# A change to a kernel

A Trainium2 kernel in Tile. Each change is traced through the code before it is run; then its result is given, and at the end why.

## The inputs

From the reference program:

~~~python
kernel_name = 'mk_flamingo_gated_d2_seqx_r4_3807a4'
~~~

The reference program's inputs, by name, type and shape:

~~~text
x: float32 [16, 256, 256]
ctx_1024: float32 [16, 256, 256]
g_xattn: float32 [2]
g_ffn: float32 [2]
L0_xattn_Wq: float32 [256, 256]
L0_xattn_bq: float32 [256]
L0_xattn_Wk: float32 [256, 256]
L0_xattn_bk: float32 [256]
L0_xattn_Wv: float32 [256, 256]
L0_xattn_bv: float32 [256]
L0_xattn_Wo: float32 [256, 256]
L0_xattn_bo: float32 [256]
L0_ffn_gate_w: float32 [8, 256]
L0_ffn_w1: float32 [8, 256, 896]
L0_ffn_w2: float32 [8, 896, 256]
L0_ffn_w3: float32 [8, 256, 896]
L1_xattn_Wq: float32 [256, 256]
L1_xattn_bq: float32 [256]
L1_xattn_Wk: float32 [256, 256]
L1_xattn_bk: float32 [256]
L1_xattn_Wv: float32 [256, 256]
L1_xattn_bv: float32 [256]
L1_xattn_Wo: float32 [256, 256]
L1_xattn_bo: float32 [256]
L1_ffn_router_weight: float32 [16, 256]
L1_ffn_e_bias: float32 [16]
L1_ffn_gate_w: float32 [16, 128, 256]
L1_ffn_up_w: float32 [16, 128, 256]
L1_ffn_down_w: float32 [16, 256, 128]
L1_ffn_sh_gate_w: float32 [256, 256]
L1_ffn_sh_up_w: float32 [256, 256]
L1_ffn_sh_down_w: float32 [256, 256]
~~~

## The kernel

This version passes the check below. Parts that the changes do not touch are left out, as marked.

~~~python
import math
from contextlib import ExitStack
import concourse.bass as bass
import concourse.tile as tile
from concourse import mybir
from concourse.masks import make_identity
from concourse._compat import with_exitstack
F32 = mybir.dt.float32
F16 = mybir.dt.float16
BF16 = mybir.dt.bfloat16
I32 = mybir.dt.int32
U32 = mybir.dt.uint32
AF = mybir.ActivationFunctionType
ALU = mybir.AluOpType
AX = mybir.AxisListType
PSUM = bass.MemoryType.PSUM
DRAM = bass.MemoryType.DRAM
P = 128
B, S, D = 16, 256, 256
NH, DH = 16, 16
NT = B * S // P
E0, F0, CAP = 8, 896, 80
FC = F0 // P
CR = 256
NC0 = B * CAP // CR
T0 = 4 * B * P
E1, I1 = 16, 128
K1, NG = 4, 4
PG = 256
ND = 1
GB = (8, B - ND - 8)
NPA = tuple(4 * g + 16 for g in GB)
NPG = sum(NPA)
SEGE = (1, 3, 5, 7, 9, 11, 13, 14)
WS = 64.0
EPS = 1e-5
TCK = dict(schedule_with_timeline_sim=True)
HP = 300
PB = (2, 1, 2, 2, 1)
EX, EX2 = 3, 2
WA, WB, WE = 0.5, 1.0, 0.5
SEG = 2
NB = 3
NV = 3
NX = 7
M0 = 9
MQ = 33
SH0 = 27
SHQ = 2
PL = (1, 1)
LA = 3
NX16 = 4
PX = 4
F1 = (4, 4, 5, 5, 6, 6, 7, 7, 8, 12, 13, 13, 14, 14, 15, 15, 16, 16, 17, 18)
PGQ = 12
PGE, PGL = 1, 4
W0 = 19
SHD = 8
LOE = 1
CBM = 1
HPE, HPO = 1, 1500
LP = (0, 2, 1)
AQ = 0
CXB = 2
WBB = 5
DNF = ((0.3, 1.0), (0.0, 0.6))
LT = 27
class Net:
    def __init__(self, ctx, tc, t):
        self.ctx, self.tc, self.nc, self.t = ctx, tc, tc.nc, t
        nc = self.nc
        self.cp = ctx.enter_context(tc.tile_pool(name="cp", bufs=1))
        self.dp = ctx.enter_context(tc.tile_pool(name="dp", bufs=1, space=DRAM))
        cp = self.cp
        self.ident = cp.tile([P, P], F32, tag="ident", name="ident")
        make_identity(nc, self.ident)
        self.identh = cp.tile([P, P], F16, tag="identh", name="identh")
        nc.vector.tensor_copy(self.identh, self.ident)
        self.negh = cp.tile([P, 8], F32, tag="negh", name="negh")
        nc.vector.memset(self.negh, -0.5)
        graw = cp.tile([P, 4], F32, tag="graw", name="graw")
        nc.sync.dma_start(graw, t["g"])
        self.tg = cp.tile([P, 4], F32, tag="tg", name="tg")
        nc.scalar.activation(self.tg, graw, AF.Tanh)
        self.tgw = cp.tile([P, 4], F32, tag="tgw", name="tgw")
        nc.vector.tensor_scalar(self.tgw, self.tg, 1.0 / WS, None, ALU.mult)
        self.x1q, self.scq = [], []
        self.X, self.crs, self.env, self.st, self.cnt = {}, {}, {}, {}, {}
        self.sx, self.late = None, False
    def tl(self, tag, shape, dt, name, bufs=1, sxb=1):
        n = self.cnt[tag] = self.cnt.get(tag, -1) + 1
        if self.sx is not None and n % 2:
            return self.sx.tile(shape, dt, tag=tag, name=name, bufs=sxb)
        return (self.pp if tag == "PT" else self.sp).tile(shape, dt, tag=tag, name=name, bufs=bufs)
    def dma(self, out, in_):
        return self.nc.sync.dma_start(out, in_)
    def dmaa(self, out, in_):
        return (self.nc.scalar if AQ else self.nc.sync).dma_start(out, in_)
    def rowsof(self, ap, b):
        return ap[b * S : b * S + S].rearrange("(t p) d -> p t d", p=P)
    def load_x(self, b, src, pool=None, tag="X", bufs=None):
        x = (pool or self.xp).tile([P, 2, D], F32, tag=tag, bufs=bufs or NX, name=f"X_{b}_{src.name if hasattr(src, 'name') else id(src)}")
        self.dma(x, src if len(src.shape) == 3 else self.rowsof(src, b))
        self.X[b] = x
    def fill(self, dst, r0, r1, c=1280):
        for r in range(r0, r1, c):
            n = min(c, r1 - r) // P
            self.dma(dst[r : r + n * P].rearrange("(p c) (a d) -> p (c a) d", p=P, a=2), self.zf.unsqueeze(1).broadcast_to([P, 2 * n, D]))
    def setup_moe(self):
        nc, cp, t = self.nc, self.cp, self.t
        self.tri = cp.tile([P, 2, P], BF16, tag="tri", name="tri")
        nc.vector.memset(self.tri, 1.0)
        nc.gpsimd.affine_select(self.tri[:, 0, :], self.tri[:, 0, :], pattern=[[1, P]], compare_op=ALU.is_ge, fill=0.0, base=0, channel_multiplier=-1)
        self.io8 = cp.tile([P, E0], F32, tag="io8", name="io8")
        nc.gpsimd.iota(self.io8, pattern=[[1, E0]], base=0, channel_multiplier=0, allow_small_or_imprecise_dtypes=True)
        g0 = cp.tile([P, 2, E0], F32, tag="g0", name="g0")
        nc.sync.dma_start(g0, t["gateT"].rearrange("(c p) e -> p c e", p=P))
        self.gT0 = cp.tile([P, 2, 2, E0], F16, tag="gT0", name="gT0")
        nc.scalar.activation(self.gT0[:, 0], g0, AF.Copy, scale=WS)
        nc.vector.scalar_tensor_tensor(self.gT0[:, 1], g0, WS, self.gT0[:, 0], ALU.mult, ALU.subtract)
        self.zb = cp.tile([P, B, 2, 2], F32, tag="zb", name="zb")
        nc.gpsimd.iota(self.zb.rearrange("p b i k -> p (b i k)"), pattern=[[P, 4 * B]], base=0, channel_multiplier=1, allow_small_or_imprecise_dtypes=True)
        self.rows = cp.tile([P, B, 2, 2], I32, tag="rows", name="rows")
        self.rowg = cp.tile([P, B, 2, 2], I32, tag="rowg", name="rowg")
        self.cw = cp.tile([P, B, 2, 2], F32, tag="cw", name="cw")
        self.XS0 = self.dp.tile([T0 + E0 * B * CAP, 2 * D], F16, tag="XS0", name="XS0")
        self.YD = self.dp.tile([P + E0 * B * CAP, D], F32, tag="YD", name="YD")
        self.WD = [[self.dp.tile([P, 6, D], F16, tag=f"WD{e}_{f}", name=f"WD{e}_{f}") for f in range(FC)] for e in range(E0)]
        self.dma(self.YD[:P].rearrange("p (a d) -> p a d", a=2), self.zf.bitcast(F32).unsqueeze(1).broadcast_to([P, 2, P]))
    def setup_moe1(self):
        nc, cp, t = self.nc, self.cp, self.t
        V = nc.vector
        rr = cp.tile([P, 2, E1], F32, tag="rr", name="rr")
        nc.sync.dma_start(rr, t["rwT"].rearrange("(c p) e -> p c e", p=P))
        self.rT = cp.tile([P, 2, 2, E1], F16, tag="rT", name="rT")
        nc.scalar.activation(self.rT[:, 0], rr, AF.Copy, scale=WS)
        V.scalar_tensor_tensor(self.rT[:, 1], rr, WS, self.rT[:, 0], ALU.mult, ALU.subtract)
        self.eb = cp.tile([P, E1], F32, tag="eb", name="eb")
        nc.sync.dma_start(self.eb, t["ebias"])
        self.io16 = cp.tile([P, E1], F32, tag="io16", name="io16")
        nc.gpsimd.iota(self.io16, pattern=[[1, E1]], base=0, channel_multiplier=0, allow_small_or_imprecise_dtypes=True)
        self.pidx = cp.tile([P, 1], F32, tag="pidx", name="pidx")
        nc.gpsimd.iota(self.pidx, pattern=[[1, 1]], base=0, channel_multiplier=1, allow_small_or_imprecise_dtypes=True)
        self.gtie = cp.tile([P, 2, NG, NG], F32, tag="gtie", name="gtie")
        V.memset(self.gtie, 1.0)
        nc.gpsimd.affine_select(self.gtie[:, 0], self.gtie[:, 0], pattern=[[1, NG], [-1, NG]], compare_op=ALU.is_ge, fill=0.0, base=-1, channel_multiplier=0)
        nc.gpsimd.affine_select(self.gtie[:, 1], self.gtie[:, 1], pattern=[[-1, NG], [1, NG]], compare_op=ALU.is_ge, fill=0.0, base=-1, channel_multiplier=0)
        self.cw1 = cp.tile([P, NT, K1], F32, tag="cw1", name="cw1")
        self.rows1 = cp.tile([P, NT, K1], I32, tag="rows1", name="rows1")
        self.pst = cp.tile([P, 4, E1], F32, tag="pst", name="pst")
        V.memset(self.pst, 0.0)
        self.XN1 = self.dp.tile([NT * P, 2 * D], F16, tag="XN1", name="XN1")
        self.XS1 = self.dp.tile([NPG * PG, 2 * D], F16, tag="XS1", name="XS1")
        self.Y1 = self.dp.tile([NPG * PG, D], F32, tag="Y1", name="Y1")
        self.WD1 = self.dp.tile([E1, P, 3, 2, D], F16, tag="WD1", name="WD1")
        self.wd = cp.tile([P, 2 * ND, E1], F32, tag="wd", name="wd")
        self.pid, self.dn, self.todo, self.glus = {}, {}, [], 0
    def setup_dram(self):
        dp = self.dp
        self.DR1 = [dp.tile([2, 3, D, S], F16, tag=f"DR1_{b}", name=f"DR1_{b}") for b in range(B)]
        self.VD1, self.X1D, self.X2D, self.X3D = ([dp.tile([P, 2, D], F32, tag=f"{n}_{b}", name=f"{n}_{b}") for b in range(B)] for n in ("VD1", "X1D", "X2D", "X3D"))
        self.zf = self.cp.tile([P, D], F16, tag="zf", name="zf")
        self.nc.vector.memset(self.zf, 0.0)
    def ln(self, x, nm, n=2):
        nc, sp = self.nc, self.sp
        st = sp.tile([P, n, 6], F32, tag="lnst", name=f"lnst_{nm}")
        mv = sp.tile([P, n, 2], F32, tag="lnmv", name=f"lnmv_{nm}")
# ... lines 168 to 170 left out
        ve = sp.tile([P, n], F32, tag="lnve", name=f"lnve_{nm}")
        nc.vector.tensor_scalar(ve, mv[:, :, 1], EPS, None, ALU.add)
        rs = sp.tile([P, n], F32, tag="lnrs", name=f"lnrs_{nm}")
        nc.gpsimd.tensor_tensor(rs, ve, self.negh[:, :n], ALU.pow)
        xn = sp.tile([P, n, D], F32, tag="lnxn", name=f"lnxn_{nm}")
        for i in range(n):
            nc.vector.tensor_scalar(xn[:, i, :], x[:, i, :], mv[:, i, 0:1], rs[:, i : i + 1], ALU.subtract, ALU.mult)
        return xn
    def losub(self, out, a, b):
        (self.nc.vector if self.late else self.nc.gpsimd).tensor_tensor(out, a, b, ALU.subtract)
    def split16(self, src, tag, nm, bufs=1):
        nc = self.nc
        s16 = self.tl(tag, [P, 2, 2, D], F16, f"{tag}_{nm}", bufs)
        nc.scalar.activation(s16[:, :, 0, :], src, AF.Copy)
        self.losub(s16[:, :, 1, :], src, s16[:, :, 0, :])
        return s16
    def to_t(self, s16, tag, nm, bufs=1):
        dst = self.tl(tag, [P, 4, S], F16, f"{tag}_{nm}", bufs)
        for i in range(2):
            self.nc.sync.dma_start_transpose(dst[:, :, i * P : i * P + P], s16[:, i].rearrange("p h d -> p (h d)"))
        return dst
    def logits(self, pl, xT, w):
        for i in range(2):
            k = 0
            for cc in range(2):
                for a, x in ((0, 0), (1, 0), (0, 1)):
                    self.nc.tensor.matmul(pl[:, i, :], xT[:, 2 * a + cc, i * P : i * P + P], w[:, x, cc, :], start=k == 0, stop=k == 5)
                    k += 1
    def route0(self, b):
        nc, sp, psp = self.nc, self.sp, self.psM
        V = nc.vector
# ... lines 202 to 206 left out
        pl = psp.tile([P, 2, E0], F32, tag="psm", name=f"pl_{nm}")
        self.logits(pl, xT, self.gT0)
        mx = sp.tile([P, 2], F32, tag="rmx", name=f"mx_{nm}")
        V.tensor_reduce(mx, pl, AX.X, ALU.max)
        pe = sp.tile([P, 2, E0], F32, tag="rpe", name=f"pe_{nm}")
        V.tensor_tensor(pe, pl, mx.unsqueeze(2).broadcast_to([P, 2, E0]), ALU.subtract)
        nc.scalar.activation(pe, pe, AF.Exp, scale=1.0 / WS)
        sm = sp.tile([P, 2], F32, tag="rsm", name=f"sm_{nm}")
        V.tensor_reduce(sm, pe, AX.X, ALU.add)
        V.reciprocal(sm, sm)
        V.tensor_tensor(pe, pe, sm.unsqueeze(2).broadcast_to([P, 2, E0]), ALU.mult)
        v8 = sp.tile([P, 2, 8], F32, tag="rv8", name=f"v8_{nm}")
        i8 = sp.tile([P, 2, 8], U32, tag="ri8", name=f"i8_{nm}")
        for i in range(2):
            V.max(v8[:, i, :], pe[:, i, :])
            V.max_index(i8[:, i, :], v8[:, i, :], pe[:, i, :])
        ix = sp.tile([P, 2, 2], F32, tag="rix", name=f"ix_{nm}")
        V.tensor_copy(ix, i8[:, :, :2])
        mk = sp.tile([P, 2, 2, E0], F32, tag="rmk", name=f"mk_{nm}")
        for i in range(2):
            V.tensor_tensor(mk[:, i], self.io8.unsqueeze(1).broadcast_to([P, 2, E0]), ix[:, i, :].unsqueeze(2).broadcast_to([P, 2, E0]), ALU.is_equal)
        mb = sp.tile([P, 2, E0], BF16, tag="rmb", name=f"mb_{nm}")
        V.tensor_tensor(mb, mk[:, :, 0, :], mk[:, :, 1, :], ALU.add)
        yield
        pc = psp.tile([P, 2, E0], F32, tag="psm", name=f"pc_{nm}")
        nc.tensor.matmul(pc[:, 0, :], self.tri[:, 0, :], mb[:, 0, :], start=True, stop=True)
        nc.tensor.matmul(pc[:, 1, :], self.tri[:, 1, :], mb[:, 0, :], start=True, stop=False)
        nc.tensor.matmul(pc[:, 1, :], self.tri[:, 0, :], mb[:, 1, :], start=False, stop=True)
        cnt = sp.tile([P, 2, E0], F32, tag="rcn", name=f"cnt_{nm}")
        V.tensor_copy(cnt, pc)
        kp = sp.tile([P, 2, E0], F32, tag="rkp", name=f"kp_{nm}")
        V.scalar_tensor_tensor(kp, cnt, float(CAP), mb, ALU.is_le, ALU.mult)
        V.tensor_tensor(kp, kp, cnt, ALU.mult)
        pk = sp.tile([P, 2, 2], F32, tag="rpk", name=f"pk_{nm}")
        for i in range(2):
            V.tensor_tensor(mk[:, i], mk[:, i], kp[:, i, :].unsqueeze(1).broadcast_to([P, 2, E0]), ALU.mult)
        V.tensor_reduce(pk, mk, AX.X, ALU.add)
        kk = sp.tile([P, 2, 2], F32, tag="rkk", name=f"kk_{nm}")
        V.tensor_scalar(kk, pk, 0.0, None, ALU.is_gt)
        V.scalar_tensor_tensor(self.cw[:, b], v8[:, :, :2], self.tg[:, 1:2], kk, ALU.mult, ALU.mult)
        c0 = b * CAP // CR
        thr = (c0 + 1) * CR - b * CAP
        V.scalar_tensor_tensor(ix, ix, float(CR), pk, ALU.mult, ALU.add)
        if thr < CAP:
            V.tensor_scalar(pk, pk, float(thr), float((E0 - 1) * CR), ALU.is_gt, ALU.mult)
            V.tensor_tensor(ix, ix, pk, ALU.add)
        V.scalar_tensor_tensor(ix, ix, float(T0 + b * CAP + c0 * (E0 - 1) * CR - 1), self.zb[:, b], ALU.add, ALU.subtract)
        V.tensor_tensor(ix, ix, kk, ALU.mult)
        V.tensor_tensor(ix, ix, self.zb[:, b], ALU.add)
        V.tensor_copy(self.rows[:, b], ix)
        V.tensor_scalar(self.rowg[:, b], ix, float(P - T0), self.pidx, ALU.add, ALU.max)
        yield
        for i in range(2):
            for k in range(2):
                self.scq.append((self.XS0, self.rows[:, b, i, k : k + 1], x16[:, i], "scatter0"))
    def drain(self, n):
        for i in range(n):
            if self.scq:
                self.scatter(*self.scq.pop(0))
            yield
    def scatter(self, dst, idx, src, group):
        inst = self.nc.gpsimd.indirect_dma_start(out=dst, out_offset=bass.IndirectOffsetOnAxis(ap=idx, axis=0), in_=src.rearrange("p h d -> p (h d)"), in_offset=None)
        self.tc.declare_no_dep(inst.ins, group=group, reason="scatters write distinct rows")
        self.tc.add_to_no_dep_group(group, inst.ins)
        self.tc.declare_no_dep(inst.ins, group=group.replace("scatter", "load"), reason="blocks are loaded once all of their rows are written")
    def combine0(self, b):
        nc = self.nc
        self.load_x(b, self.X1D[b])
        x = self.X[b]
        n = P + E0 * CR * (((b + 1) * CAP - 1) // CR + 1)
        yield
        for i in range(2):
            for k in range(2):
                g = self.sp.tile([P, D], F32, tag="cg", name=f"cg_{b}_{i}_{k}", bufs=3)
                nc.gpsimd.indirect_dma_start(out=g, out_offset=None, in_=self.YD[:n], in_offset=bass.IndirectOffsetOnAxis(ap=self.rowg[:, b, i, k : k + 1], axis=0))
                nc.vector.scalar_tensor_tensor(x[:, i], g, self.cw[:, b, i, k : k + 1], x[:, i], ALU.mult, ALU.add)
                yield
    def glu(self, pu, hT, sl, silu=False, lo=0):
        nc = self.nc
        if silu:
            nc.scalar.activation(sl, pu[:, 0], AF.Silu, scale=1.0 / WS)
            nc.vector.scalar_tensor_tensor(sl, pu[:, 1], 1.0 / WS, sl, ALU.mult, ALU.mult)
        else:
            nc.scalar.activation(sl, pu[:, 0], AF.Tanh, scale=0.5 / WS)
            nc.vector.scalar_tensor_tensor(sl, sl, 1.0, pu[:, 0], ALU.add, ALU.mult)
            nc.vector.scalar_tensor_tensor(sl, sl, 0.5 / WS / WS, pu[:, 1], ALU.mult, ALU.mult)
        nc.scalar.activation(hT[:, 0], sl, AF.Copy)
        self.glus += 1
        e = nc.vector if lo and self.glus % lo == 0 else nc.gpsimd
        e.tensor_tensor(hT[:, 1], sl, hT[:, 0], ALU.subtract)
    def moe0(self):
        nc, tc, t = self.nc, self.tc, self.t
        V = nc.vector
        with ExitStack() as c:
            sp = c.enter_context(tc.tile_pool(name="m0", bufs=2, side="right", reuse_waits="tile"))
            seq = [(ch, e, f) for ch in range(NC0) for e in range(E0) for f in range(FC)]
            raws, w13, w2, xg = {}, {}, {}, {}
            def load_raw(n):
                if n < E0 * FC:
                    ch, e, f = seq[n]
                    r = sp.tile([P, 3, D], F32, tag="raw", name=f"raw_{n}")
                    for i, k in enumerate(("w1", "w3")):
                        self.dma(r[:, i].rearrange("p (c j) -> p c j", j=P), t[k][e, :, f * P : f * P + P].rearrange("(c p) j -> p c j", p=P))
                    self.dma(r[:, 2], t["w2"][e, f * P : f * P + P, :])
                    raws[n] = r
            def load_w(n):
                if n >= len(seq):
                    return
                ch, e, f = seq[n]
                a = w13[n] = sp.tile([P, 2, 2, D], F16, tag="w13", name=f"w13_{n}", bufs=LA + 2)
                b = w2[n] = sp.tile([P, 2, D], F16, tag="w2", name=f"w2_{n}", bufs=FC + LA + 2)
                wd = self.WD[e][f]
                if ch:
                    self.dma(a.rearrange("p a n d -> p (a n) d"), wd[:, :4])
                    self.dma(b, wd[:, 4:])
                    return
                r = raws.pop(n)
                nc.scalar.activation(a[:, 0], r[:, :2], AF.Copy, scale=WS)
# ... lines 325 to 329 left out
            def load_x(n):
                if n < len(seq) and seq[n][2] == 0:
                    ch, e, f = seq[n]
                    x = xg[ch, e] = sp.tile([P, 4, CR], F16, tag="xg", name=f"xg_{ch}_{e}")
                    r0 = T0 + (ch * E0 + e) * CR
                    i = nc.sync.dma_start_transpose(x, self.XS0[r0 : r0 + CR])
                    tc.add_to_no_dep_group("load0", i.ins)
            def up(n, hT):
                ch, e, f = seq[n]
                w, x = w13.pop(n), xg[ch, e]
                pu = self.psU.tile([P, 2, CR], F32, tag="pu", name=f"pu0_{n}")
                for i in range(2):
                    k = 0
                    for cc in range(2):
                        for a, h in ((0, 0), (0, 1), (1, 0)):
                            nc.tensor.matmul(pu[:, i], w[:, a, i, cc * P : cc * P + P], x[:, 2 * h + cc], start=k == 0, stop=k == 5)
                            k += 1
                sl = sp.tile([P, CR], F32, tag="sl", name=f"sl0_{n}")
                self.glu(pu, hT[:, :, f], sl)
            def down(n0, hT):
                ch, e, f = seq[n0]
                py = self.psY.tile([P, 2, D], F32, tag="pu", name=f"py0_{n0}")
# ... lines 352 to 363 left out
                ys = sp.tile([P, 2, D], F32, tag="ys", name=f"ys0_{n0}")
# ... lines 365 to 375 left out
            for n in range(len(seq) + FC):
                load_raw(n + LA + 2)
                load_w(n + LA)
                if n % FC == 0:
                    load_x(n + FC)
                    hp = hT if n else None
                    if n < len(seq):
                        hT = sp.tile([P, 2, FC, CR], F16, tag="hT", name=f"hT0_{n}")
# ... lines 384 to 390 left out
    def route1(self, b):
# ... lines 392 to 401 left out
        pl = self.psM.tile([P, 2, E1], F32, tag="psm", name=f"pl_{nm}")
        self.logits(pl, xT, self.rT)
        if not self.x1q:
            self.sc1 = sp.tile([P, 2 * SEG, E1], F32, tag="gsc", name=f"sc_{nm}")
# ... lines 406 to 419 left out
    def place1(self, sp, psp, t0, q):
        nc = self.nc
        V = nc.vector
        n = 2 * len(q)
        nm = f"g1_{t0}"
        def tl(shape, tag, dt=F32):
            return sp.tile(shape, dt, tag=f"g{tag}", name=f"{tag}_{nm}", bufs=1)
# ... lines 427 to 489 left out
        pc = psp.tile([P, n + 1, E1], F32, tag="psm", name=f"pc_{nm}")
# ... lines 491 to 499 left out
        need, npn, lo, hi, base, d, u, z = (st[:, i] for i in range(8))
# ... lines 501 to 533 left out
    def make_proj(self, L, idx, tp, after=None):
        nc, t, wp, sp = self.nc, self.t, self.wp, self.sp
        whl = wp.tile([P, 2, len(idx), 2, D], F16, tag=f"whl{L}", name=f"whl{L}")
        raws = {}
        for i in idx:
            raws[i] = tp.tile([P, 2, D], F32, tag=f"wraw{L}{i}", name=f"wraw{L}_{i}")
# ... lines 540 to 542 left out
        bqkv = wp.tile([P, 3, 2], F32, tag=f"bqkv{L}", name=f"bqkv{L}")
# ... lines 544 to 548 left out
        bo = tp.tile([1, D], F32, tag=f"bo{L}", name=f"bo{L}")
        self.dma(bo, t[f"bo{L}"])
        bob = wp.tile([64, D + P], F16, tag=f"bob{L}", name=f"bob{L}")
# ... lines 552 to 554 left out
        pb = self.psM.tile([P, 512], F32, tag="psm", name=f"pb{L}")
# ... lines 556 to 562 left out
    def proj(self, L, ps, wi, xh, xl):
        w = self.env[L][0][wi]
        for oc in range(2):
            n = 0
            for kc in range(2):
                for a, x in ((0, xh), (0, xl), (1, xh)):
                    self.nc.tensor.matmul(ps[:, oc, :], w[:, a, kc, oc * P : oc * P + P], x[:, kc, :], start=n == 0, stop=n == 5)
                    n += 1
            yield
    def split_qk(self, L, ps, wi, dr, nm):
        nc, sp = self.nc, self.sp
        bqkv = self.env[L][1]
        qb = sp.tile([P, 2, S], F32, tag="qb", name=f"qb_{nm}")
# ... lines 576 to 583 left out
        h = sp.tile([P, 2, 2, S], F16, tag="st2", name=f"st2_{nm}")
# ... lines 585 to 589 left out
    def load_ctx(self, b):
        if b < B and b not in self.crs:
            self.crs[b] = self.xp.tile([P, 2, S], F32, tag="cr", name=f"cr_{b}", bufs=2)
            self.dma(self.crs[b], self.t["ctxT"].rearrange("(c p) s -> p c s", p=P)[:, :, b * S : b * S + S])
    def ctx_split(self, b):
        nc = self.nc
        self.load_ctx(b)
        self.load_ctx(b + 1)
        cr = self.crs.pop(b)
        ch = self.sp.tile([P, 2, S], F16, tag="ch", name=f"ch_{b}")
        cl = self.sp.tile([P, 2, S], F16, tag="cl", name=f"cl_{b}")
        nc.scalar.activation(ch, cr, AF.Copy)
        nc.gpsimd.tensor_tensor(cl, cr, ch, ALU.subtract)
        return ch, cl
    def kv(self, L, b, c, dr, VZ):
# ... lines 605 to 607 left out
        pk = self.psM.tile([P, 2, S], F32, tag="psm", name=f"pk{L}_{b}")
        yield from self.proj(L, pk, 1, ch, cl)
        self.split_qk(L, pk, 1, dr, f"k{L}_{b}")
        pv = self.psM.tile([P, 2, S], F32, tag="psm", name=f"pv{L}_{b}")
        for kc in range(2):
# ... lines 613 to 625 left out
    def kv1(self, b):
        yield from self.kv(1, b, self.cst.pop(b), self.DR1[b], None)
    def attn_setup(self):
        nc, tc, t = self.nc, self.tc, self.t
        self.setup_dram()
        self.wp = wp = self.ctx2.enter_context(tc.tile_pool(name="wp", bufs=1))
        self.xp = self.ctx2.enter_context(tc.tile_pool(name="xp", bufs=NX))
        self.sp = self.ctx2.enter_context(tc.tile_pool(name="sp", bufs=2))
        self.pp = self.qx.enter_context(tc.tile_pool(name="pp", bufs=4))
        self.dq = self.ctx2.enter_context(tc.tile_pool(name="dq", bufs=3, space=DRAM))
        self.psT = self.px.enter_context(tc.tile_pool(name="psT", bufs=PB[0], space=PSUM))
        self.psA = self.px.enter_context(tc.tile_pool(name="psA", bufs=PB[1], space=PSUM))
        self.psM = self.px.enter_context(tc.tile_pool(name="psM", bufs=PB[2], space=PSUM))
        with tc.tile_pool(name="tp", bufs=1, side="right", reuse_waits="tile") as tp:
            self.load_x(0, t["x"])
            self.make_proj(0, (1, 0, 2, 3), tp, lambda i: self.load_ctx(0))
            self.rope = wp.tile([P, 3, S], F32, tag="rope", name="rope")
# ... lines 643 to 648 left out
            self.mk = mk = wp.tile([P, 2, P], F32, tag="mk", name="mk")
# ... lines 650 to 653 left out
            self.nmk = nmk = wp.tile([P, 3, P], F32, tag="nmk", name="nmk")
# ... lines 655 to 658 left out
            for i in range(NV):
                vz = self.pp.tile([P, 2, NH, 32], F32, bufs=1, tag=f"vz{i}", name=f"vz_{i}")
# ... lines 661 to 665 left out
            one = tp.tile([2, 8, S], F16, tag="one", name="one")
            nc.gpsimd.memset(one, 1.0)
            for i in range(NB):
                qk = self.pp.tile([113, 2, 8, S], F16, bufs=1, tag=f"qk{i}", name=f"qk_{i}")
# ... lines 670 to 672 left out
    def stage_a(self, L, b, fill):
        nc, sp = self.nc, self.sp
        it = L * B + b
        QK, VZ = self.QKb[it % NB], self.VZb[it % NV]
        dr = self.DR1[b] if L else self.dq.tile([2, 3, D, S], F16, tag="dr", name=f"dr_{b}")
# ... lines 678 to 692 left out
        pq = self.psM.tile([P, 2, S], F32, tag="psm", name=f"pq{L}_{b}")
# ... lines 694 to 700 left out
    def stage_b(self, L, b):
        nc, tc, sp = self.nc, self.tc, self.sp
        QK, VZ = self.st[L * B + b]
        def score(hp, hf, qc, n):
            return QK[64 * hf : 64 * hf + 48, 0, hp, qc * P : qc * P + P], QK[64 * hf : 64 * hf + 48, 1, hp, :n]
        for gr in range(2):
            nm = sp.tile([P, 2, 2, 4], F32, tag="nm", name=f"nm{L}_{b}_{gr}")
            for qc in range(2):
                n = P if L == 1 and qc == 0 else S
                nh = 2 * S // n
                for h2 in range(4 // nh):
                    ss = [self.psE.tile([P, nh, n], F32, tag="pss", name=f"s{L}_{b}_{gr}_{qc}_{h2}_{hf}") for hf in range(2)]
                    for u in range(nh):
                        for hf in range(2):
                            q, k = score(4 * gr + nh * h2 + u, hf, qc, n)
                            nc.tensor.matmul(ss[hf][:, u, :], q, k, start=True, stop=True)
                    for hf in range(2):
                        if L == 0:
                            nc.vector.tensor_reduce(nm[:, qc, hf, nh * h2 : nh * h2 + nh], ss[hf], AX.X, ALU.max, negate=True)
                            continue
                        jk = sp.tile([P, S], BF16, tag="jk", name=f"jk{L}_{b}_{gr}_{qc}_{h2}_{hf}")
                        m = self.nmk[:, 0, :] if qc == 0 else self.nmk[:, 1:3, :].rearrange("p a k -> p (a k)")
                        for u in range(nh):
                            h = nh * h2 + u
                            nc.vector.tensor_tensor_reduce(jk[:, :n], ss[hf][:, u, :], m, 1.0, -3.0e38, ALU.add, ALU.max, nm[:, qc, hf, h : h + 1])
                    yield
            hp = tc.high_priority(offset=HP)
            hp.__enter__()
            m16 = sp.tile([P, 2, 8], F16, tag="m16", name=f"m16{L}_{b}_{gr}")
            nc.vector.tensor_scalar(m16, nm.rearrange("p c f h -> p c (f h)"), -1.0 if L else 1.0, None, ALU.mult)
            pm = self.psM.tile([8, 2, P], F16, tag="psm", name=f"pm{L}_{b}_{gr}")
            for qc in range(2):
                nc.tensor.transpose(pm[:, qc, :], m16[:, qc], self.identh)
            mt = sp.tile([8, S], F16, tag="mt", name=f"mt{L}_{b}_{gr}")
# ... lines 735 to 742 left out
    def stage_c(self, L, b):
        nc, sp = self.nc, self.sp
        QK, VZ = self.st[L * B + b]
        def score(g, j, kc, q0):
            r0 = 64 * (j // 2)
            return QK[r0 : r0 + 49, 1, 2 * g + j % 2, kc * P : kc * P + P], QK[r0 : r0 + 49, 0, 2 * g + j % 2, q0:]
        OT = [None, None]
        PTs = {}
        av = [None]
        def avm(g):
            if g % 2 == 0:
                av[0] = self.psA.tile([P, 2, S], F32, tag="psa", name=f"av{L}_{b}_{g}")
            a = av[0]
            for kc in range(2):
                q0 = P if L == 1 and kc == 1 else 0
                for j in range(4):
                    nc.tensor.matmul(a[32 * j : 32 * j + 32, g % 2, q0:], VZ[:, kc, 8 * (j // 2) + 2 * g + j % 2, :], PTs[g, kc][:, j, q0:], start=kc == 0, stop=kc == 1)
                yield
            if g % 2 == 1:
                o = OT[g // 2] = self.tl("OT", [P, 2, S], F32, f"OT{L}_{b}_{g}", 3)
                nc.scalar.activation(o, a, AF.Copy)
        for g in range(4):
            for kc in range(2):
                PT = PTs[g, kc] = self.tl("PT", [P, 4, S], F32, f"PT{L}_{b}_{g}_{kc}", 4, PX)
                q0 = kc * P if L else 0
                nh = 2
                ss = [self.psT.tile([P, nh, S - q0], F32, tag="pss", name=f"t{L}_{b}_{g}_{kc}_{i}") for i in range(4 // nh)]
                for j in (0, 2, 1, 3):
                    k, q = score(g, j, kc, q0)
                    nc.tensor.matmul(ss[j // nh][:, j % nh, :], k, q, start=True, stop=True)
                for i in range(4 // nh):
                    nc.scalar.activation(PT[:, nh * i : nh * i + nh, q0:], ss[i], AF.Exp, scale=0.25)
                    yield
                if L == 0:
                    blk = PT[:, :, kc * P : kc * P + P]
                    nc.gpsimd.tensor_tensor(blk, blk, self.mk[:, kc : kc + 1, :].broadcast_to([P, 4, P]), ALU.mult)
                    continue
                for qc in range(kc, 2):
                    blk = PT[:, :, qc * P : qc * P + P]
                    sg = 1 if qc == kc else -1
                    nc.gpsimd.affine_select(blk, blk, pattern=[[0, 4], [sg, P]], compare_op=ALU.is_ge, fill=0.0, base=0, channel_multiplier=-sg)
            if g > 0:
                yield from avm(g - 1)
        yield from avm(3)
        self.st[L * B + b] = OT
    def stage_e(self, L, b, post):
        nc, sp = self.nc, self.sp
        OT = self.st.pop(L * B + b)
        w, bqkv, bob = self.env[L]
        O = self.tl("O", [P, 2, D], F32, f"O{L}_{b}")
        for i in range(2):
            po = self.psM.tile([P, 4, P], F32, tag="psm", name=f"pn{L}_{b}_{i}")
# ... lines 795 to 797 left out
            rec = sp.tile([P, NH, 1], F32, tag="rec", name=f"rec{L}_{b}_{i}")
            nc.vector.reciprocal(rec, pv[:, :, 16:17])
            nc.vector.tensor_tensor(O[:, i, :].rearrange("p (h d) -> p h d", d=16), pv[:, :, :16], rec.broadcast_to([P, NH, 16]), ALU.mult)
            yield
        oT = self.to_t(self.split16(O, "a16", f"o{L}_{b}"), "oT", f"{L}_{b}")
        yield
        yield
        po = self.psM.tile([P, 2, S], F32, tag="psm", name=f"po{L}_{b}")
        x = self.X[b]
        for i in range(2):
            n = 0
            for cc in range(2):
                for a, h in ((0, 0), (0, 1), (1, 0)):
                    nc.tensor.matmul(po[:, i, :], oT[:, 2 * h + cc, i * P : i * P + P], w[3][:, a, cc, :], start=n == 0, stop=False)
                    n += 1
            nc.tensor.matmul(po[:, i, :], bob[:, D:], bob[:, :D], start=False, stop=True)
            nc.vector.scalar_tensor_tensor(x[:, i], po[:, i, :], self.tgw[:, 2 * L : 2 * L + 1], x[:, i], ALU.mult, ALU.add)
            yield
        if not post:
            self.dma(self.rowsof(self.t["out"], b), x)
            self.X.pop(b)
        elif L == 0:
            self.dma(self.X1D[b], x)
    def shared(self, b):
        xT = self.mp.tile([P, 4, S], F16, tag="shx", name=f"shx_{b}", bufs=2)
        self.nc.sync.dma_start_transpose(xT, self.XN1[b * S : b * S + S])
        self.load_x(b + B, self.X2D[b], self.xp, "cr", 2)
        x = self.X.pop(b + B)
        yield
        yield from self.shared_mlp(b, x, xT)
        self.dma(self.X3D[b], x)
    def shared_mlp(self, b, x, xT):
        nc, sp = self.nc, self.sp
        hs = []
        for h in range(2):
            pu = self.psU.tile([P, 2, S], F32, tag="pu", name=f"shu_{b}_{h}")
# ... lines 834 to 839 left out
            hT = sp.tile([P, 2, S], F16, tag=("ch", "cl")[h], name=f"shh_{b}_{h}")
# ... lines 841 to 844 left out
        py = self.psY.tile([P, 2, D], F32, tag="pu", name=f"shy_{b}")
# ... lines 846 to 853 left out
    def m1_setup(self):
        nc = self.nc
        sh = self.wp.tile([P, 2, 4, 2, D], F16, tag="whl0", name="SH")
        self.SH = sh.rearrange("p a b c d -> p (a b c d)")[:, : 12 * D].rearrange("p (e n a d) -> p e n a d", e=2, n=3, a=2)
        for e in range(E1, -1, -2):
            for n in range(3):
                raw = self.xp.tile([P, 2, D], F32, tag="cr", name=f"raw1_{e}_{n}", bufs=2)
                self.dma(raw, self.t["wm1"][:, e : e + 2, n])
                w = self.SH[:, :, n] if e == E1 else self.sp.tile([P, 2, 2, D], F16, tag="st2", name=f"w1s_{e}_{n}")
# ... lines 863 to 867 left out
    def close_group(self, i):
        nc, V = self.nc, self.nc.vector
        V.memset(self.pst[:, 0], 0.0)
        V.memset(self.pst[:, 2], float(sum(NPA[: i + 1])))
        pe = self.sp.tile([P, E1 + 1], F32, tag="gpe", name=f"gpe_{i}", bufs=1)
        V.tensor_tensor(pe[:, :E1], self.pst[:, 3], self.io16, ALU.mult)
        V.tensor_reduce(pe[:, E1:], pe[:, :E1], AX.X, ALU.add)
        pp = self.psM.tile([1, P], F32, tag="psm", name=f"gpp_{i}")
        nc.tensor.transpose(pp, pe[:, E1:], self.ident)
        self.pid[i] = self.cp.tile([1, P], I32, tag=f"pid{i}", name=f"pid_{i}")
        V.tensor_copy(self.pid[i], pp)
    def pages(self, g, psU, psY, W1=None):
        nc, sp = self.nc, self.mp
        V = nc.vector
# ... lines 882 to 892 left out
        def load(k):
            if k >= np_ or k % 2:
                return
            xT = xts[k // 2] = sp.tile([P, 4, 2 * PG], F16, tag="xT1", name=f"m1x_{p0 + k}", bufs=3)
            i = nc.sync.dma_start_transpose(xT, self.XS1[(p0 + k) * PG : (p0 + k + 2) * PG])
            self.tc.add_to_no_dep_group("load1", i.ins)
        def loadw(k):
            if k >= np_:
                return
            ww = sp.tile([P, 6 * D + 2], F16, tag="wb", name=f"m1wb_{p0 + k}", bufs=WBB)
# ... lines 903 to 912 left out
        def up(k):
            xT, wb = xts[k // 2], wbs[k]
            pu = psU.tile([P, 2, PG], F32, tag="pu", name=f"m1pu_{p0 + k}")
# ... lines 916 to 922 left out
            sl = sp.tile([P, PG], F32, tag="sl1", name=f"m1sl_{p0 + k}", bufs=2)
            hT = sp.tile([P, 2, PG], F16, tag="hT1", name=f"m1hT_{p0 + k}", bufs=3)
            self.glu(pu, hT, sl, W1 is not None, LOE)
            return hT
        def down(k, hT):
            wb = wbs.pop(k)
            py = psY.tile([P, 2, D], F32, tag="pu", name=f"m1py_{p0 + k}")
            for j in range(2):
                for i, (a, x) in enumerate(((0, 0), (0, 1), (1, 0))):
                    nc.tensor.matmul(py[:, j], hT[:, a, j * P : j * P + P], wb[:, 2, x, :], start=i == 0, stop=i == 2)
            ys = sp.tile([P, 2, D], F32, tag="ys1", name=f"m1ys_{p0 + k}", bufs=2)
            nc.scalar.activation(ys, py, AF.Copy, scale=1.0 / WS)
            r0 = (p0 + k) * PG
            self.dmaa(self.Y1[r0 : r0 + PG].rearrange("(c p) d -> p c d", p=P), ys)
# ... lines 937 to 940 left out
        for k in range(np_ + 1):
# ... lines 942 to 946 left out
            if k:
                down(k - 1, prev)
                while segs and segs[0][2] <= k:
                    a, b, bd = segs.pop(0)
                    self.todo += [(tt, p0 + bd) for tt in range(a, b)]
                if self.todo and k % CBM == 0:
                    self.comb(*self.todo.pop(0))
            prev = hT
            yield
    def dense(self, b, psU, psY, W1):
# ... lines 957 to 959 left out
        def up(e):
            pu = psU.tile([P, 2, PG], F32, tag="pu", name=f"dpu_{b}_{e}")
            for n in range(2):
                i = 0
                for cc in range(2):
                    for a, v in ((0, 0), (0, 1), (1, 0)):
                        nc.tensor.matmul(pu[:, n], W1[:, e, n, a, cc * P : cc * P + P], xT[:, 2 * v + cc], start=i == 0, stop=i == 5)
                        i += 1
            sl = sp.tile([P, PG], F32, tag="sl1", name=f"dsl_{b}_{e}", bufs=2)
            hT = sp.tile([P, 2, PG], F16, tag="hT1", name=f"dhT_{b}_{e}", bufs=3)
            self.glu(pu, hT, sl, True, LOE)
            return hT
        def down(e, hT):
            py = psY.tile([P, 2, D], F32, tag="pu", name=f"dpy_{b}_{e}")
            for j in range(2):
                for i, (a, v) in enumerate(((0, 0), (0, 1), (1, 0))):
                    nc.tensor.matmul(py[:, j], hT[:, a, j * P : j * P + P], W1[:, e, 2, v, :], start=i == 0, stop=i == 2)
            for j in range(2):
                nc.vector.scalar_tensor_tensor(x[:, j], py[:, j], self.wd[:, 2 * (b - B + ND) + j, e : e + 1], x[:, j], ALU.mult, ALU.add)
# ... lines 979 to 987 left out
    def comb(self, tt, bound):
        nc, sp = self.nc, self.mp
        b = tt // 2
        if tt % 2 == 0:
            self.load_x(b + 2 * B, self.X3D[b], self.mp, "cx", CXB)
        xt = self.X[b + 2 * B][:, tt % 2, :]
        for k in range(K1):
            g = sp.tile([P, D], F32, tag="g1", name=f"m1g_{tt}_{k}", bufs=4)
            nc.gpsimd.indirect_dma_start(out=g, out_offset=None, in_=self.Y1[: bound * PG], in_offset=bass.IndirectOffsetOnAxis(ap=self.rows1[:, tt, k : k + 1], axis=0))
            nc.vector.scalar_tensor_tensor(xt, g, self.cw1[:, tt, k : k + 1], xt, ALU.mult, ALU.add)
        if tt % 2:
            self.dma(self.rowsof(self.t["out"], b), self.X.pop(b + 2 * B))
def chain(*gs):
    for g in gs:
        yield from g
def prio(tc, g, o):
    while True:
        with tc.high_priority(offset=o):
            try:
                next(g)
            except StopIteration:
                return
        yield
def take(g, n):
    for _ in range(n):
        try:
            next(g)
        except StopIteration:
            return
        yield
def merge(gens):
    live = [[g[0], 0, g[1], *(g[2:] or (0.0, 1.0))] for g in gens]
    while live:
        e = min(live, key=lambda v: v[3] + (v[4] - v[3]) * (v[1] + 1) / v[2])
        try:
            next(e[0])
            e[1] += 1
        except StopIteration:
            live.remove(e)
@with_exitstack
def net_kernel(ctx, tc, t, phases=(0, 1, 2, 3)):
    net = Net(ctx, tc, t)
    top = max(phases)
    with ExitStack() as net.ctx2, ExitStack() as net.qx, ExitStack() as net.px, ExitStack() as right:
        net.attn_setup()
        early = ExitStack()
        net.psE = early.enter_context(tc.tile_pool(name="psE", bufs=EX, space=PSUM))
        net.px.callback(early.close)
        net.sx = early.enter_context(tc.tile_pool(name="sxE", bufs=1, side="right", reuse_waits="tile"))
        moe = m1 = pg = pgt = None
        sh = []
        shn = 0
        nit = B if top < 2 else 2 * B
        for it in range(nit + 4 + PL[1]):
            if it == M0 and top > 0:
                early.close()
                net.psE, net.sx = net.psT, None
                net.psU = early.enter_context(tc.tile_pool(name="psU", bufs=PB[3], space=PSUM))
                net.psY = early.enter_context(tc.tile_pool(name="psY", bufs=PB[4], space=PSUM))
                moe = net.moe0()
            gens = []
            net.late = it >= LT
            if it < nit:
                L, b = divmod(it, B)
                fl = []
                if top > 0 and it < 4:
                    n0 = E0 * CAP * B // 4
                    fl.append((net.XS0, T0 + it * n0, T0 + (it + 1) * n0))
                if top > 2:
                    for u, v in enumerate(F1):
                        if v == it and u * 1280 < NPG * PG:
                            fl.append((net.XS1, u * 1280, min(NPG * PG, (u + 1) * 1280)))
                gens.append((net.stage_a(L, b, fl), 10 - 6 * L, 0.0, WA))
                if L == 0 and top > 1:
                    gens.append((net.kv1(b), 4, WA, 1.0))
            if 0 <= it - 1 < nit:
                L, b = divmod(it - 1, B)
                gens.append((net.stage_b(L, b), 18 - 4 * L, 0.0, WB))
            if 0 <= it - 2 < nit:
                L, b = divmod(it - 2, B)
                gens.append((net.stage_c(L, b), 24, 0.0, 1.0))
            if 0 <= it - 3 < nit:
                L, b = divmod(it - 3, B)
                post = top > 2 * L
                e = net.stage_e(L, b, post)
                if post and not PL[L]:
                    e = chain(e, (net.route0, net.route1)[L](b))
                gens.append((e, 6 if not post or PL[L] else 12, 0.0, 1.0))
            if 0 <= it - 4 < nit:
                L, b = divmod(it - 4, B)
                if top > 2 * L and PL[L]:
                    gens.append(((net.route0, net.route1)[L](b), 6 + 3 * L, 0.0, 1.0))
            if B <= it + 1 < nit:
                gens.append((net.combine0(it + 1 - B), 5, 0.0, 1.0))
            if net.scq:
                n = 8 if it > B + 4 else 4
                gens.append((net.drain(n), n, 0.0, 1.0))
            if moe and it < B + 12:
                gens.append((take(moe, MQ), MQ, 0.0, 1.0))
            if it == SH0 and top > 2:
                for _ in moe:
                    pass
                early.close()
                if LP[0]:
                    net.psE = early.enter_context(tc.tile_pool(name="psE2", bufs=LP[0], space=PSUM))
                net.psU = early.enter_context(tc.tile_pool(name="psU2", bufs=LP[1], space=PSUM))
                net.psY = early.enter_context(tc.tile_pool(name="psY2", bufs=LP[2], space=PSUM)) if LP[2] else net.psU
                net.mp = right.enter_context(tc.tile_pool(name="mp", bufs=1, side="right", reuse_waits="tile"))
                sh = m1_shared(net)
            if it == W0 and top > 2:
                m1 = net.m1_setup()
            if m1 and it < W0 + 7:
                gens.append((take(m1, 4), 4, 0.0, 1.0))
            if it == B + GB[0] + 4 and top > 2:
                net.close_group(0)
                gens.append((net.drain(16), 12, 0.0, 1.0))
            if it == 2 * B + 2 and top > 2:
                net.qx.close()
                wq = net.ctx2.enter_context(tc.tile_pool(name="w1p", bufs=1, reuse_waits="tile"))
                W1 = wq.tile([P, E1, 6 * D], F16, tag="W1", name="W1")
                for e in range(E1):
                    net.dma(W1[:, e], net.WD1[e].rearrange("p n a d -> p (n a d)"))
            if it == B + GB[0] + 5 and top > 2:
                pg = net.pages(0, net.psU, net.psY)
            if pg:
                q = PGQ if it < 2 * B + PGE else PGL
                pgt = take(pg, q)
                gens.append((pgt, q, 0.0, 1.0))
            if it >= SH0 and top > 2:
                k = min(SHQ, SHD - shn, it - 2 * B + 13 - PL[1] - shn)
                shn += k
                gens.append((take(sh, 4 * k), 4 * k + 1, 0.0, 1.0))
            if it >= 2 * B + HPE:
                gens = [(prio(tc, g[0], HPO), *g[1:]) if g[0] is not pgt else g for g in gens]
            merge(gens)
        while net.scq:
            for _ in net.drain(1):
                pass
        for g in (moe, m1, sh, pg):
            for _ in g or ():
                pass
# ... lines 1129 to 1133 left out
        if top > 2:
            net.close_group(1)
            net.px.close()
            psU = right.enter_context(tc.tile_pool(name="psU3", bufs=4, space=PSUM, reuse_waits="tile"))
            psY = right.enter_context(tc.tile_pool(name="psY3", bufs=4, space=PSUM, reuse_waits="tile"))
            net.psU, net.psY = psU, psY
            W = W1.rearrange("p e (n a d) -> p e n a d", n=3, a=2)
            gens = [(net.pages(1, psU, psY, W1), 2 * NPA[1] + 2, 0.0, 1.0)]
            gens += [(net.dense(b, psU, psY, W), 37, *DNF[b - B + ND]) for b in range(B - ND, B)]
            merge(gens)
            while net.todo:
                net.comb(*net.todo.pop(0))
def m1_shared(net):
    for b in range(SHD):
        yield from net.shared(b)
def layout(inputs):
# ... lines 1150 to 1154 left out
    g = np.stack([f["g_xattn"][0], f["g_ffn"][0], f["g_xattn"][1], f["g_ffn"][1]])
    a["g"] = np.broadcast_to(g[None], (P, 4))
    for L in range(2):
        ws = [f[f"L{L}_xattn_W{n}"] for n in "qkvo"]
# ... lines 1159 to 1170 left out
    def upw(w, ne):
        return w.T.reshape(2, P, ne, P).transpose(1, 2, 0, 3).reshape(P, ne, D)
    g1, u1 = (upw(f[f"L1_ffn_{k}"].reshape(E1 * I1, D), E1) for k in ("gate_w", "up_w"))
    sg, su = (upw(f[f"L1_ffn_{k}"], 2) for k in ("sh_gate_w", "sh_up_w"))
# ... lines 1175 to 1183 left out
def build(arrays, phases=(0, 1, 2, 3)):
    import concourse.bacc as bacc
    nc = bacc.Bacc("TRN2", target_bir_lowering=False, num_devices=1)
    t = {n: nc.dram_tensor(f"in_{n}", a.shape, mybir.dt.from_np(a.dtype), kind="ExternalInput").ap() for n, a in arrays.items()}
    t["out"] = nc.dram_tensor("out_0", (B * S, D), F32, kind="ExternalOutput").ap()
    with tile.TileContext(nc, **TCK) as tc:
        net_kernel(tc, t, phases)
    return nc
def kernel(**inputs):
    from concourse.bass_utils import run_bass_kernel_spmd as run
    arrays = layout(inputs)
    nc = build(arrays)
    r = run(nc, [{f"in_{n}": a for n, a in arrays.items()}], core_ids=[0])
    return r.results[0]["out_0"].reshape(B, S, D)
~~~

## The check

Each version is built for the chip and then run in the instruction-level simulator with its race detector on. The run must end, and the outputs must be finite and agree with the reference within bounds. A version can fail by a data race, a semaphore race, a deadlock, NaN or inf, wrong values, a read of memory that it has not written, or a refusal by the build. The simulator fills memory that was never written with NaN and refuses most reads of bytes that still belong to an earlier tile. Tile gives a tile its slot at its first write; tiles of one tag take their slots in the order in which the code first writes them, while other ready work may be reordered; a deadlock over slots is found when the kernel is built. The race detector takes semaphore waits and drains, with what follows from them, as order. Queue order serves between TensorE's matmuls and transposes, except in the row-tile case below; on another engine it does not order a compute instruction's write after an earlier compute instruction's read, whatever the distance. It also counts as data races, when nothing orders them, two engines on one PSUM bank and 32-partition quadrant, reads included; two matmuls from different row tiles of one tiling mode into one bank and quadrant; and two Pool instructions in which different Q7 cores both read or both write the same 16 partitions, the cores being counted from each operand's start partition. A wait on an engine's compute instruction covers its earlier compute instructions. Most reads of SBUF or PSUM bytes last written under another tensor's name are refused, padding included.

## Change 1, to the kernel above

~~~diff
--- before.py
+++ after.py
@@ -31,7 +31,7 @@
 GB = (8, B - ND - 8)
 NPA = tuple(4 * g + 16 for g in GB)
 NPG = sum(NPA)
-SEGE = (1, 3, 5, 7, 9, 11, 13, 14)
+SEGE = (1, 3, 5, 6, 7, 9, 11, 13, 14)
 WS = 64.0
 EPS = 1e-5
 TCK = dict(schedule_with_timeline_sim=True)
@@ -62,7 +62,10 @@
 LP = (0, 2, 1)
 AQ = 0
 CXB = 2
+DR = 0
+NH4 = 1
 WBB = 5
+ANC = (1, 1, 1)
 DNF = ((0.3, 1.0), (0.0, 0.6))
 LT = 27
 class Net:
@@ -86,7 +89,7 @@
         nc.vector.tensor_scalar(self.tgw, self.tg, 1.0 / WS, None, ALU.mult)
         self.x1q, self.scq = [], []
         self.X, self.crs, self.env, self.st, self.cnt = {}, {}, {}, {}, {}
-        self.sx, self.late = None, False
+        self.sx, self.late, self.anc = None, False, None
     def tl(self, tag, shape, dt, name, bufs=1, sxb=1):
         n = self.cnt[tag] = self.cnt.get(tag, -1) + 1
         if self.sx is not None and n % 2:
@@ -176,6 +179,8 @@
         for i in range(n):
             nc.vector.tensor_scalar(xn[:, i, :], x[:, i, :], mv[:, i, 0:1], rs[:, i : i + 1], ALU.subtract, ALU.mult)
         return xn
+    def paced(self, on):
+        return self.tc.issue_after(self.anc) if on and self.anc is not None else ExitStack()
     def losub(self, out, a, b):
         (self.nc.vector if self.late else self.nc.gpsimd).tensor_tensor(out, a, b, ALU.subtract)
     def split16(self, src, tag, nm, bufs=1):
@@ -265,7 +270,8 @@
                 self.scatter(*self.scq.pop(0))
             yield
     def scatter(self, dst, idx, src, group):
-        inst = self.nc.gpsimd.indirect_dma_start(out=dst, out_offset=bass.IndirectOffsetOnAxis(ap=idx, axis=0), in_=src.rearrange("p h d -> p (h d)"), in_offset=None)
+        with self.paced(ANC[0]):
+            inst = self.nc.gpsimd.indirect_dma_start(out=dst, out_offset=bass.IndirectOffsetOnAxis(ap=idx, axis=0), in_=src.rearrange("p h d -> p (h d)"), in_offset=None)
         self.tc.declare_no_dep(inst.ins, group=group, reason="scatters write distinct rows")
         self.tc.add_to_no_dep_group(group, inst.ins)
         self.tc.declare_no_dep(inst.ins, group=group.replace("scatter", "load"), reason="blocks are loaded once all of their rows are written")
@@ -278,7 +284,8 @@
         for i in range(2):
             for k in range(2):
                 g = self.sp.tile([P, D], F32, tag="cg", name=f"cg_{b}_{i}_{k}", bufs=3)
-                nc.gpsimd.indirect_dma_start(out=g, out_offset=None, in_=self.YD[:n], in_offset=bass.IndirectOffsetOnAxis(ap=self.rowg[:, b, i, k : k + 1], axis=0))
+                with self.paced(ANC[1]):
+                    nc.gpsimd.indirect_dma_start(out=g, out_offset=None, in_=self.YD[:n], in_offset=bass.IndirectOffsetOnAxis(ap=self.rowg[:, b, i, k : k + 1], axis=0))
                 nc.vector.scalar_tensor_tensor(x[:, i], g, self.cw[:, b, i, k : k + 1], x[:, i], ALU.mult, ALU.add)
                 yield
     def glu(self, pu, hT, sl, silu=False, lo=0):
@@ -765,7 +772,7 @@
             for kc in range(2):
                 PT = PTs[g, kc] = self.tl("PT", [P, 4, S], F32, f"PT{L}_{b}_{g}_{kc}", 4, PX)
                 q0 = kc * P if L else 0
-                nh = 2
+                nh = 4 if q0 and NH4 else 2
                 ss = [self.psT.tile([P, nh, S - q0], F32, tag="pss", name=f"t{L}_{b}_{g}_{kc}_{i}") for i in range(4 // nh)]
                 for j in (0, 2, 1, 3):
                     k, q = score(g, j, kc, q0)
@@ -775,12 +782,13 @@
                     yield
                 if L == 0:
                     blk = PT[:, :, kc * P : kc * P + P]
-                    nc.gpsimd.tensor_tensor(blk, blk, self.mk[:, kc : kc + 1, :].broadcast_to([P, 4, P]), ALU.mult)
+                    self.anc = nc.gpsimd.tensor_tensor(blk, blk, self.mk[:, kc : kc + 1, :].broadcast_to([P, 4, P]), ALU.mult).ins
                     continue
                 for qc in range(kc, 2):
                     blk = PT[:, :, qc * P : qc * P + P]
                     sg = 1 if qc == kc else -1
-                    nc.gpsimd.affine_select(blk, blk, pattern=[[0, 4], [sg, P]], compare_op=ALU.is_ge, fill=0.0, base=0, channel_multiplier=-sg)
+                    i = nc.gpsimd.affine_select(blk, blk, pattern=[[0, 4], [sg, P]], compare_op=ALU.is_ge, fill=0.0, base=0, channel_multiplier=-sg)
+                    self.anc = i.ins
             if g > 0:
                 yield from avm(g - 1)
         yield from avm(3)
@@ -993,7 +1001,8 @@
         xt = self.X[b + 2 * B][:, tt % 2, :]
         for k in range(K1):
             g = sp.tile([P, D], F32, tag="g1", name=f"m1g_{tt}_{k}", bufs=4)
-            nc.gpsimd.indirect_dma_start(out=g, out_offset=None, in_=self.Y1[: bound * PG], in_offset=bass.IndirectOffsetOnAxis(ap=self.rows1[:, tt, k : k + 1], axis=0))
+            with self.paced(ANC[2]):
+                nc.gpsimd.indirect_dma_start(out=g, out_offset=None, in_=self.Y1[: bound * PG], in_offset=bass.IndirectOffsetOnAxis(ap=self.rows1[:, tt, k : k + 1], axis=0))
             nc.vector.scalar_tensor_tensor(xt, g, self.cw1[:, tt, k : k + 1], xt, ALU.mult, ALU.add)
         if tt % 2:
             self.dma(self.rowsof(self.t["out"], b), self.X.pop(b + 2 * B))
@@ -1036,7 +1045,7 @@
         net.sx = early.enter_context(tc.tile_pool(name="sxE", bufs=1, side="right", reuse_waits="tile"))
         moe = m1 = pg = pgt = None
         sh = []
-        shn = 0
+        shn = mqn = 0
         nit = B if top < 2 else 2 * B
         for it in range(nit + 4 + PL[1]):
             if it == M0 and top > 0:
@@ -1083,7 +1092,10 @@
                 n = 8 if it > B + 4 else 4
                 gens.append((net.drain(n), n, 0.0, 1.0))
             if moe and it < B + 12:
-                gens.append((take(moe, MQ), MQ, 0.0, 1.0))
+                c = sum(it > (min(B, ((c + 1) * CR - 1) // CAP + 1) - 1) + 5 for c in range(NC0))
+                q = min(MQ, (2 * E0 * FC * c - 2 * FC - 2 if c < NC0 else 9999) - mqn)
+                mqn += q
+                gens.append((take(moe, q), q, 0.0, 1.0))
             if it == SH0 and top > 2:
                 for _ in moe:
                     pass
@@ -1100,7 +1112,7 @@
                 gens.append((take(m1, 4), 4, 0.0, 1.0))
             if it == B + GB[0] + 4 and top > 2:
                 net.close_group(0)
-                gens.append((net.drain(16), 12, 0.0, 1.0))
+                gens.append((net.drain(DR), max(DR, 1), 0.0, 1.0))
             if it == 2 * B + 2 and top > 2:
                 net.qx.close()
                 wq = net.ctx2.enter_context(tc.tile_pool(name="w1p", bufs=1, reuse_waits="tile"))
~~~

### Trace

1. The hunks in order.
- `SEGE` gains the entry 6: a segment boundary, read only in lines left out.
- New constants `DR = 0`, `NH4 = 1`, `ANC = (1, 1, 1)`.
- `self.anc = None` in `__init__`.
- `paced`: returns `tc.issue_after(self.anc)` once an anchor exists.
- `scatter`: the GpSimd scatter into `XS0`/`XS1` is issued after the anchor.
- `combine0`: the gather from `YD` into tag `cg`, likewise.
- `stage_c`: `nh` becomes 4 when `q0` is nonzero; changes the count and shape of the `psT` tiles of tag `pss`.
- `stage_c`: the GpSimd mask instructions on `PT` are recorded as the anchor.
- `comb`: the gather from `Y1` into tag `g1` is issued after the anchor.
- `mqn` counter; the number of `moe` steps per iteration is capped.
- At `it == B + GB[0] + 4` the extra drain of `scq` goes from 16 to 0 scatters.

2. `nh = 4 if q0 and NH4 else 2`: when does it fire? `q0 = kc * P if L else 0`, so only L = 1, kc = 1, where q0 = 128. Layer 0 and kc = 0 keep nh = 2. `stage_c` runs for `it - 2`, so L = 1 begins at it = 18 with b = 0; the first affected trip is g = 0, kc = 1, and it recurs for g = 1, 2, 3 and every b up to 15.

3. Shapes. Before: `range(4 // 2)` gives two tiles `[128, 2, 128]` F32, 1024 bytes per partition each, each padded to its own bank. After: `range(4 // 4)` gives one tile `[128, 4, 128]` F32, 4 × 128 × 4 = 2048 bytes, exactly one bank. The tag `pss` already holds `[128, 2, 256]` F32, also 2048 bytes, so the slot size is unchanged. Each matmul writes 128 columns inside the bank. Space and the one-bank limit raise nothing.

4. Values. `ss[j // 4][:, j % 4, :]` puts head j in columns 128j to 128j+127. The single activation writes `PT[:, 0:4, 128:]`, shape `[128, 4, 128]`, equal to the shape of `ss[0]`. All four j are written before that read. Each matmul has `start=True, stop=True`; a later start clears written-bits, not data, and no matmul accumulates into this tile, so the four results survive. Indexing is right.

5. Which row tiles write that bank? `score` sets `r0 = 64 * (j // 2)` and slices `QK[r0 : r0 + 49, ...]` for both operands. The loop order is `(0, 2, 1, 3)`:
- j = 0: operands on partitions 0–48, output columns 0–127.
- j = 2: partitions 64–112, columns 256–383.
- j = 1: partitions 0–48, columns 128–255.
- j = 3: partitions 64–112, columns 384–511.
The Trainium skill, "TensorE: Matmul & The Clock Gate", states that the row position of a tile comes from the partition where `lhsT` and `rhs` start in SBUF. So j = 0, 1 belong to the row tile at 0 and j = 2, 3 to the row tile at 64, both with K = 49, one tiling mode. The stationary operand `k` has 128 columns, so every output covers partitions 0–127, all four quadrants.

6. With nh = 2, `j // nh` equalled `j // 2`, the same expression that selects `r0`: row tile 0 wrote `ss[0]`, row tile 64 wrote `ss[1]`, two live tiles in two banks. The interleaved order lets the two row tiles overlap. With nh = 4, `j // 4` is 0 for all j, so j = 0 and j = 2 are issued back to back into one bank from different row tiles.

7. Does anything order j = 0 before j = 2? They write disjoint columns and read disjoint partitions of `QK`; no printed line places a wait or drain between them, and two TensorE instructions on one bank get queue order only. The check excludes queue order across row tiles. The Trainium skill, "PSUM — Partial Sum Buffer", states that different row tiles may not access one bank at the same time, that software must synchronise them, and that such writes into one bank and quadrant were measured to collide. A wait between one pair through another dependency would still leave the pairs (2, 1) and (1, 3), over 64 trips of (b, g). This is a PSUM bank conflict, first at it = 18.

8. The `paced` hunks: can the new edge close a cycle? The anchor is a GpSimd instruction traced earlier, and the three indirect DMAs are on GpSimd, so each edge points backwards in trace order. Before the first `stage_c` (it = 2) the anchor is `None` and `ExitStack()` does nothing; the first scatters come later. The edge is NoSync, and no semaphore wait on data is removed. A slot cycle through the anchor's `PT` would need it to wait on a scatter or gather traced after it; `PT` slots are released by the `avm` matmuls of earlier groups, which read `VZ` and `PT`. The printed lines give no such cycle. `inst` is still bound for the `declare_no_dep` calls.

9. The `moe` cap, with NC0 = 16 × 80 / 256 = 5. For chunk c, `((c+1)*256 - 1)//80 + 1` is 4, 7, 10, 13, 16; minus 1 plus 5 gives thresholds 8, 11, 14, 17, 20. Each ready chunk allows 2 × 56 = 112 steps, less 16.
- it = 9, 10, 11: c = 1, cap 96; q = 33, 33, 30; mqn = 96.
- it = 12–14: cap 208; q = 33 each; mqn = 195.
- it = 15–17: cap 320; mqn = 294.
- it = 18–20: cap 432; mqn = 393.
- it ≥ 21: cap 9999, q = 33.
q is never zero or negative, so `merge` never divides by zero. Against the passing version `moe` is three steps later from it = 11 on. That is safe for its loads from `XS0`. For `combine0`, b = 0 at it = 15 reads `YD[:n]` for chunk 0, whose 112 steps are long traced; b = 3 at it = 18 needs chunk 1, about step 224 plus the lagging down steps, against mqn = 294. The yields of `moe0` are left out, so a tighter batch cannot be counted exactly.

10. `DR = 0`: `drain(0)` yields nothing, and the weight `max(0, 1) = 1` keeps `merge` legal. At it = 28 the regular drain of 8 still runs when `scq` is non-empty. `pages(0)` starts at it = 29, and its loads from `XS1` carry no dependency on scatters traced after them, so a scatter left in the queue too long would give a stale or racing read. The queue length depends on `SEGE`, `route1` and `place1`, which are left out. The extra boundary at 6 appears to flush group 0 earlier; this cannot be closed from the printed lines. Any fault here falls at it ≥ 29.

11. Weighing. The conflict of steps 5–7 follows from printed lines alone, does not depend on the schedule, and is met at the first layer-1 `stage_c`, g = 0, kc = 1. The build has no ground shown for refusal: the tile fits its bank and all operands are legal. The open points of steps 9 and 10 are only possible, and that of step 10 comes later. The forecast is failure by a data race: matmuls from row tiles 0 and 64 into the single `ss[0]` bank.

Verdict before the run: it fails with a data race (chance of passing: 7 in 100).

### Result

The version failed with a data race.

~~~text
PsumBankConflict: PSUM bank conflict (core 0): PE WRITE(t1_0_0_1_0_12791) and the earlier PE WRITE(t1_0_0_1_0_12791) both use PSUM bank 1, partitions 0-31, and nothing orders them: the earlier instruction is PE instruction #10998 and engine PE is only synchronized with PE instructions through #10966. PSUM collision: two Tensor Engine matmuls from different row tiles (stationary operands at SBUF partitions 0 and 64, tiling mode 64x128) write the same PSUM bank quadrant (partitions 0-127 and 0-127) without ordering. The PE array runs different row tiles of one tiling mode concurrently; on trn2 this is NRT error 1004 (PSUM_COLLISION) at 4 or more fp32 columns per matmul and silently wrong sums at 1-2 columns.
Prior Instruction I-12792 :  PE Matmult wait:S[DVE_49]>=1603 out=[dt.float32@t1_0_0_1_0_12791_set:[[512, 128], [1, 128]]] in=[dt.float16@qk_1_391_set+128:[[4096, 49], [1, 128]], dt.float16@qk_1_391_set+2176:[[4096, 49], [1, 128]]] start_tensor_calc=True stop_tensor_calc=True tile_size=(64, 128) tile_position=(0, 0) ldweights=False 
Current Instruction I-12793 :  PE Matmult out=[dt.float32@t1_0_0_1_0_12791_set+256:[[512, 128], [1, 128]]] in=[dt.float16@qk_1_391_set+262272:[[4096, 49], [1, 128]], dt.float16@qk_1_391_set+264320:[[4096, 49], [1, 128]]] start_tensor_calc=True stop_tensor_calc=True tile_size=(64, 128) tile_position=(64, 0) ldweights=False 
~~~

## Trying a fix

Steps 5 to 7 found this fault: `t1_0_0_1_0` is the merged `ss[0]`; PE #10998, tile_position (64, 0), follows (0, 0) into bank 1, synchronized only through #10966. Each row tile needs its own bank, so the `nh = 4` line is itself the fault.

~~~diff
--- before.py
+++ after.py
@@ -64,5 +64,4 @@
 CXB = 2
 DR = 0
-NH4 = 1
 WBB = 5
 ANC = (1, 1, 1)
@@ -773,5 +772,5 @@
                 PT = PTs[g, kc] = self.tl("PT", [P, 4, S], F32, f"PT{L}_{b}_{g}_{kc}", 4, PX)
                 q0 = kc * P if L else 0
-                nh = 4 if q0 and NH4 else 2
+                nh = 2
                 ss = [self.psT.tile([P, nh, S - q0], F32, tag="pss", name=f"t{L}_{b}_{g}_{kc}_{i}") for i in range(4 // nh)]
                 for j in (0, 2, 1, 3):
~~~

With `nh = 2`, `j // nh` again equals `j // 2`, so heads 0 and 1 fill one live tile and heads 2 and 3 another, in separate banks. The bank budget is that of the passing version. `stage_b` already splits by `hf`. The pacing, the `moe` cap, the new `SEGE` entry and `DR = 0` stay; the remaining risk is a late `XS1` scatter at it 29, which the left-out lines cannot exclude. Chance of passing: 82 in 100.

The patched version passed the check.

The run confirms that two tiles in two banks end the conflict; the patched version was not run on a chip. The try misread one number: the message gives #10998 to the earlier matmul, the one at tile_position (0, 0), and the matmul at (64, 0) follows it. Nor is a bank for each row tile the only cure: a wait between the row tiles' writes would also order them. The patch cures the fault with no added order. It gives up one part of the change, the single four-head tile and its single activation for layer 1, kc = 1. The pacing, the `moe` cap, `DR = 0` and the new `SEGE` entry passed together; no run tested any of them alone.

## Why change 1 failed

The rule that decides the case is in the message and in the Trainium skill, "PSUM — Partial Sum Buffer": different row tiles of one tiling mode must not write one bank and quadrant unsynchronised, even at disjoint columns. Before the change, `j // nh` with nh = 2 matched the `j // 2` that selects the row tile, so each had its own bank. A chip would be harmed too: the page reports error 1004 from 4 fp32 columns per matmul, and these write 128.

The trace in hindsight. The forecast was right, for the right cause. Steps 5 and 6 decided it, and step 7 found no order between the two writes. Step 9's counts recompute (thresholds 8, 11, 14, 17, 20; mqn 96, 195, 294, 393), though steps 9 and 10 rested on left-out lines, and step 10's reading of `SEGE` was a guess. The patched version keeps `paced`, the `moe` cap, `DR = 0` and the new `SEGE`, so the doubts of steps 8 to 10 caused no failure in the simulator.

To carry over. When a change merges PSUM tiles so that more matmul outputs share one bank, list the start partition of each matmul's operands. If outputs from different row tiles of one tiling mode now land in one bank and quadrant with no wait or drain that orders them, disjoint columns and queue order do not make it safe.
